# Two macaron transformer layers with expert FFNs, grouped-query and latent attention

A Trainium2 kernel in Tile, and a series of changes to it. Each change is traced through the code, then its result is given.

The input holds 16 sequences of 256 tokens, cut into `NBLK` = 8 blocks of 512 tokens that stay in SBUF as the tiles `xs[t]` through all six stages. The main loop runs 48 steps; it writes the code of step n + 1's preparation (layernorm, transpose and, for the FFN stages, gating) before the body of step n, so the tiles of `pre` and `small` overlap across steps. TensorE multiplies and transposes into two PSUM pools, `psa` with two slots of two banks and `psb` with four slots of one bank, which fill the eight banks; VectorE and ScalarE evacuate them. Each stage opens its own SBUF pool after the previous one has been closed. No semaphore is written by hand: the framework tracks reads and writes of every tile, emits the waits, and releases a slot when all accessors of its tile are done.

## The inputs

The reference program's inputs, by name, type and shape:

~~~text
L0_attn_x: float32 [16, 256, 128]
L0_attn_Wq: float32 [128, 128]
L0_attn_bq: float32 [128]
L0_attn_Wk: float32 [128, 32]
L0_attn_bk: float32 [32]
L0_attn_Wv: float32 [128, 32]
L0_attn_bv: float32 [32]
L0_attn_Wo: float32 [128, 128]
L0_attn_bo: float32 [128]
L0_ffn_gate_w: float32 [8, 128]
L0_ffn_experts_gate_up: float32 [8, 352, 128]
L0_ffn_experts_down: float32 [8, 128, 176]
L0_ffn_shared_gate_w: float32 [352, 128]
L0_ffn_shared_up_w: float32 [352, 128]
L0_ffn_shared_down_w: float32 [128, 352]
L0_ffn_shared_expert_gate_w: float32 [1, 128]
L1_attn_W_DQ: float32 [128, 32]
L1_attn_b_DQ: float32 [32]
L1_attn_W_UQ: float32 [32, 1024]
L1_attn_b_UQ: float32 [1024]
L1_attn_W_DKV: float32 [128, 32]
L1_attn_b_DKV: float32 [32]
L1_attn_W_UK: float32 [32, 1024]
L1_attn_b_UK: float32 [1024]
L1_attn_W_UV: float32 [32, 1024]
L1_attn_b_UV: float32 [1024]
L1_attn_W_QR: float32 [32, 256]
L1_attn_b_QR: float32 [256]
L1_attn_W_KR: float32 [128, 32]
L1_attn_b_KR: float32 [32]
L1_attn_W_O: float32 [1024, 128]
L1_attn_b_O: float32 [128]
L1_ffn_W1: float32 [128, 32]
L1_ffn_b1: float32 [32]
L1_ffn_W2: float32 [32, 8]
L1_ffn_b2: float32 [8]
L1_ffn_Wa: float32 [8, 128, 512]
L1_ffn_Wb: float32 [8, 512, 128]
~~~

## The kernel

This version passes the check below.

~~~python
import math
from contextlib import ExitStack
import concourse.bass as bass
import concourse.tile as tile
from concourse import mybir
from concourse.bass import ts
from concourse.masks import make_identity
from concourse._compat import with_exitstack
F32 = mybir.dt.float32
AF = mybir.ActivationFunctionType
ALU = mybir.AluOpType
AX = mybir.AxisListType
PSUM = bass.MemoryType.PSUM
P = 128
D = 128
SEQ = 256
TB = 512
NB = TB // SEQ
NTT = TB // P
NST = SEQ // P
EPS = 1e-5
E0, I0, SI0, K0 = 8, 176, 352, 2
R0 = E0 * I0 + SI0
NK0 = (R0 + P - 1) // P
H0, G0, J0, HD0 = 16, 4, 4, 8
SCALE0 = HD0 ** 0.5
H1, DK1, DR1, DC1 = 8, 128, 32, 32
SCALE1 = 1.0 / math.sqrt(DK1 + DR1)
Z1, FF1, RH1, K1 = 8, 512, 32, 3
NF1 = FF1 // P
@with_exitstack
def macaron_kernel(ctx: ExitStack, tc: tile.TileContext, a: dict, out: bass.AP):
    nc = tc.nc
    x = a["x"]
    NT = x.shape[0]
    NBLK = NT // TB
    cpool = ctx.enter_context(tc.tile_pool(name="const", bufs=1))
    small = ctx.enter_context(tc.tile_pool(name="small", bufs=3))
    pre = ctx.enter_context(tc.tile_pool(name="pre", bufs=2))
    psa = ctx.enter_context(tc.tile_pool(name="psa", bufs=2, space=PSUM))
    psb = ctx.enter_context(tc.tile_pool(name="psb", bufs=4, space=PSUM))
    def pa(shape):
        return psa.tile(shape, F32, tag="pa", name="pa")
    def pb(shape):
        return psb.tile(shape, F32, tag="pb", name="pb")
    xs = []
    for t in range(NBLK):
        xt = cpool.tile([P, NTT, D], F32, tag=f"x{t}", name=f"x{t}")
        nc.sync.dma_start(xt, x[ts(t, TB), :].rearrange("(i p) f -> p i f", p=P))
        xs.append(xt)
    def load(name, shape=None, start=0):
        src = a[name]
        t = cpool.tile(list(shape or src.shape), F32, tag=name, name=name)
        nc.gpsimd.dma_start(t[start : start + src.shape[0]], src)
        return t
    def load_rows(name):
        src = a[name]
        t = cpool.tile([P, src.shape[0]], F32, tag=name, name=name)
        nc.gpsimd.dma_start(t, src.partition_broadcast(P))
        return t
    ident = cpool.tile([P, P], F32, tag="ident", name="ident")
    make_identity(nc, ident)
    below = cpool.tile([P, E0, E0], F32, tag="below", name="below")
    nc.vector.memset(below, 0.0)
    for i in range(1, E0):
        nc.vector.memset(below[:, i, 0:i], 1.0)
    w_rt = load("w_rt")
    w_gu = cpool.tile([P, 2 * R0], F32, tag="w_gu", name="w_gu")
    for p in range(E0 // 2 + 1):
        cols = slice(p * 4 * I0, (p + 1) * 4 * I0)
        nc.gpsimd.dma_start(w_gu[:, cols], a["w_gu"][:, cols])
    w_dn = load("w_dn")
    w_q0, w_k0, w_v0, w_o0 = load("w_q0"), load("w_k0"), load("w_v0"), load("w_o0")
    b_q0, b_k0 = load("b_q0"), load("b_k0")
    b_v0, b_o0 = load_rows("b_v0"), load_rows("b_o0")
    w_r1, b_r1, w_r2, b_r2 = load("w_r1"), load("b_r1"), load("w_r2"), load_rows("b_r2")
    w_a = cpool.tile([P, Z1, FF1], F32, tag="w_a", name="w_a")
    w_b = cpool.tile([P, Z1, NF1, D], F32, tag="w_b", name="w_b")
    for e in range(Z1):
        nc.gpsimd.dma_start(w_a[:, e], a["w_a"][e])
        nc.gpsimd.dma_start(w_b[:, e], a["w_b"][e].rearrange("(f p) m -> p f m", p=P))
    w_d1, b_d1 = load("w_d1"), load("b_d1")
    w_kr, b_kr = load("w_kr"), load("b_kr")
    w_qk = cpool.tile([2 * DC1, H1 * DK1], F32, tag="w_qk", name="w_qk")
    nc.gpsimd.dma_start(w_qk[0:DC1], a["w_uq"])
    nc.gpsimd.dma_start(w_qk[DC1 : 2 * DC1], a["w_uk"])
    w_qr = load("w_qr")
    w_uv = load("w_uv", [2 * DC1, H1 * DK1], DC1)
    b_uq, b_uk, b_qr = load("b_uq"), load("b_uk"), load("b_qr")
    b_uv = load_rows("b_uv")
    w_o1, b_o1 = load("w_o1"), load_rows("b_o1")
    def transpose4(src, dst):
        pt = pb([P, NTT, P])
        for i in range(NTT):
            nc.tensor.transpose(pt[:, i, :], src[:, i, :], ident)
        nc.vector.tensor_copy(dst, pt.rearrange("p i f -> p (i f)"))
    def layernorm(t):
        xt = xs[t]
        st = small.tile([P, NTT, 6], F32, name="ln_st")
        mv = small.tile([P, NTT, 2], F32, name="ln_mv")
        for i in range(NTT):
            nc.vector.bn_stats(st[:, i, :], xt[:, i, :])
            nc.vector.bn_aggr(mv[:, i, :], st[:, i, :])
        var = small.tile([P, NTT], F32, name="ln_var")
        nc.vector.tensor_scalar(var, mv[:, :, 1], EPS, None, ALU.add)
        sd = small.tile([P, NTT], F32, name="ln_sd")
        nc.scalar.activation(sd, var, AF.Sqrt)
        y = small.tile([P, NTT], F32, name="ln_y")
        nc.vector.reciprocal(y, sd)
        z = small.tile([P, NTT], F32, name="ln_z")
        nc.vector.tensor_tensor(z, y, y, ALU.mult)
        nc.vector.tensor_tensor(z, z, var, ALU.mult)
        nc.vector.tensor_scalar(z, z, -0.5, 1.5, ALU.mult, ALU.add)
        nc.vector.tensor_tensor(y, y, z, ALU.mult)
        xn = pre.tile([P, NTT, D], F32, name="xn")
        for i in range(NTT):
            nc.vector.tensor_scalar(
                xn[:, i, :], xt[:, i, :], mv[:, i, 0:1], y[:, i : i + 1], ALU.subtract, ALU.mult
            )
        xnT = pre.tile([P, TB], F32, name="xnT")
        transpose4(xn, xnT)
        return xnT
    def softmax(dst, logits, n):
        shape = [P, n, E0]
        m = small.tile([P, n], F32, name="sm_m")
        nc.vector.tensor_reduce(m, logits, AX.X, ALU.max)
        ex = small.tile(shape, F32, name="sm_e")
        nc.vector.tensor_tensor(ex, logits, m.unsqueeze(2).to_broadcast(shape), ALU.subtract)
        nc.scalar.activation(ex, ex, AF.Exp)
        s = small.tile([P, n], F32, name="sm_s")
        nc.vector.tensor_reduce(s, ex, AX.X, ALU.add)
        nc.vector.reciprocal(s, s)
        nc.vector.tensor_tensor(dst, ex, s.unsqueeze(2).to_broadcast(shape), ALU.mult)
    def keep_top(dst, s, n, k):
        shape = [P, n, E0, E0]
        s_j = s.unsqueeze(2).to_broadcast(shape)
        s_i = s.unsqueeze(3).to_broadcast(shape)
        eq = small.tile(shape, F32, name="kt_eq")
        nc.vector.tensor_tensor(eq, s_j, s_i, ALU.is_equal)
        nc.vector.tensor_tensor(eq, eq, below.unsqueeze(1).to_broadcast(shape), ALU.mult)
        gt = small.tile(shape, F32, name="kt_gt")
        nc.vector.tensor_tensor(gt, s_j, s_i, ALU.is_gt)
        nc.vector.tensor_tensor(gt, gt, eq, ALU.add)
        rank = small.tile([P, n, E0], F32, name="kt_rank")
        nc.vector.tensor_reduce(rank, gt, AX.X, ALU.add)
        nc.vector.tensor_scalar(rank, rank, float(k), None, ALU.is_lt)
        nc.vector.tensor_tensor(dst, rank, s, ALU.mult)
    def add_half(t, yT):
        py = pb([P, NTT, D])
        for i in range(NTT):
            nc.tensor.transpose(py[:, i, :], yT[:, ts(i, P)], ident)
        nc.vector.scalar_tensor_tensor(
            xs[t].rearrange("p i f -> p (i f)"),
            py.rearrange("p i f -> p (i f)"),
            0.5,
            xs[t].rearrange("p i f -> p (i f)"),
            ALU.mult,
            ALU.add,
        )
    def moe_pre(t):
        xnT = layernorm(t)
        lg = pb([P, NTT, E0 + 1])
        for i in range(NTT):
            nc.tensor.matmul(lg[:, i, :], xnT[:, ts(i, P)], w_rt, start=True, stop=True)
        sc = small.tile([P, NTT, E0], F32, name="moe_sc")
        softmax(sc, lg[:, :, 0:E0], NTT)
        w = small.tile([P, NTT, E0], F32, name="moe_w")
        keep_top(w, sc, NTT, K0)
        ws = small.tile([P, NTT], F32, name="moe_ws")
        nc.vector.tensor_copy(ws, lg[:, :, E0])
        nc.scalar.activation(ws, ws, AF.Exp, scale=-1.0)
        nc.vector.tensor_scalar(ws, ws, 1.0, None, ALU.add)
        nc.vector.reciprocal(ws, ws)
        return xnT, w, ws
    def moe(pool, t, xnT, w, ws):
        hT = pool.tile([P, NK0, TB], F32, name="hT", bufs=2)
        def up(i):
            h = pool.tile([P, R0], F32, name="h", bufs=2)
            lhsT = xnT[:, ts(i, P)]
            for p in range(E0 // 2 + 1):
                ps = pa([P, 2, TB])
                for c in range(2):
                    nc.tensor.matmul(
                        ps[:, c, 0 : 2 * I0],
                        lhsT,
                        w_gu[:, ts(2 * p + c, 2 * I0)],
                        start=True,
                        stop=True,
                    )
                sg = pool.tile([P, 2, I0], F32, name="sg", bufs=3)
                if p < E0 // 2:
                    nc.scalar.activation(sg, ps[:, :, 0:I0], AF.Silu)
                    for c in range(2):
                        e = 2 * p + c
                        nc.vector.scalar_tensor_tensor(
                            h[:, ts(e, I0)],
                            sg[:, c, :],
                            w[:, i, e : e + 1],
                            ps[:, c, I0 : 2 * I0],
                            ALU.mult,
                            ALU.mult,
                        )
                else:
                    sgf = sg.rearrange("p c f -> p (c f)")
                    nc.scalar.activation(sgf, ps[:, 0, 0:SI0], AF.Silu)
                    nc.vector.scalar_tensor_tensor(
                        h[:, E0 * I0 : R0],
                        sgf,
                        ws[:, i : i + 1],
                        ps[:, 1, 0:SI0],
                        ALU.mult,
                        ALU.mult,
                    )
            return h
        def turn(i, h):
            for k0 in range(0, NK0, 4):
                ks = range(k0, min(k0 + 4, NK0))
                pt = pb([P, 4, P])
                for k in ks:
                    n = min(P, R0 - k * P)
                    nc.tensor.transpose(pt[0:n, k - k0, :], h[:, k * P : k * P + n], ident)
                whole = [k for k in ks if (k + 1) * P <= R0]
                dst = hT[:, k0 : k0 + len(whole), ts(i, P)]
                copy = nc.vector.tensor_copy if (k0 // 4) % 2 == 0 else nc.scalar.copy
                copy(dst, pt[:, 0 : len(whole), :])
                for k in ks:
                    if k not in whole:
                        n = R0 - k * P
                        copy(hT[0:n, k, ts(i, P)], pt[0:n, k - k0, :])
        last = None
        for i in range(NTT):
            h = up(i)
            if last is not None:
                turn(*last)
            last = (i, h)
        turn(*last)
        py = pb([P, TB])
        for k in range(NK0):
            n = min(P, R0 - k * P)
            nc.tensor.matmul(
                py, w_dn[0:n, k, :], hT[0:n, k, :], start=(k == 0), stop=(k == NK0 - 1)
            )
        yT = pool.tile([P, TB], F32, name="yT", bufs=2)
        nc.scalar.copy(yT, py)
        add_half(t, yT)
    def gqa_pre(t):
        return (layernorm(t),)
    def gqa(pool, t, xnT):
        xt = xs[t]
        nc.gpsimd.tensor_tensor(
            xt, xt, b_o0.unsqueeze(1).to_broadcast([P, NTT, D]), ALU.add
        )
        qT = pool.tile([P, TB], F32, name="qT", bufs=2)
        pq = pb([P, TB])
        nc.tensor.matmul(pq, w_q0, xnT, start=True, stop=True)
        nc.vector.tensor_scalar(qT, pq, b_q0, 1.0 / SCALE0, ALU.add, ALU.mult)
        kT = pool.tile([P, J0, TB], F32, name="kT", bufs=2)
        for j0 in range(0, J0, 2):
            pk = pa([P, 2, TB])
            for j in range(2):
                nc.tensor.matmul(pk[:, j, :], w_k0[:, j0 + j, :], xnT, start=True, stop=True)
            for j in range(2):
                nc.scalar.activation(
                    kT[:, j0 + j, :], pk[:, j, :], AF.Identity, bias=b_k0[:, j0 + j : j0 + j + 1]
                )
        v = pool.tile([P, NTT, TB], F32, name="v", bufs=2)
        for i in range(NTT):
            pv = pb([P, TB])
            nc.tensor.matmul(pv, xnT[:, ts(i, P)], w_v0, start=True, stop=True)
            nc.vector.tensor_tensor(v[:, i, :], pv, b_v0, ALU.add)
        def weights(b, g, sums):
            rows = slice(32 * g, 32 * g + 32)
            pr = []
            for st in range(NST):
                sc = pa([P, J0, SEQ])
                for j0 in range(0, J0, 2):
                    nc.tensor.matmul(
                        sc[:, j0 : j0 + 2, :],
                        qT[rows, ts(b * NST + st, P)],
                        kT[rows, j0 : j0 + 2, ts(b, SEQ)],
                        start=True,
                        stop=True,
                    )
                nm = small.tile([P, J0], F32, name="nm0", bufs=4)
                nc.vector.tensor_reduce(nm, sc, AX.X, ALU.max, negate=True)
                p = pool.tile([P, J0, SEQ], F32, name="p", bufs=4)
                for j in range(J0):
                    h = g * J0 + j
                    nc.scalar.activation(
                        p[:, j, :],
                        sc[:, j, :],
                        AF.Exp,
                        bias=nm[:, j : j + 1],
                        accum_out=sums[:, st, h : h + 1],
                    )
                pr.append(p)
            return pr
        def values(b, g, pr, po):
            rows = slice(32 * g, 32 * g + 32)
            pT = pool.tile([P, J0 * NST, SEQ], F32, name="pT", bufs=2)
            for st in range(NST):
                for half in range(2):
                    pt = pb([P, 2, NST, P])
                    for j in range(2):
                        for s in range(NST):
                            nc.tensor.transpose(
                                pt[:, j, s, :], pr[st][:, 2 * half + j, ts(s, P)], ident
                            )
                    dst = pT[:, ts(half, 4), ts(st, P)]
                    src = pt.rearrange("p j s q -> p (j s) q")
                    if half == 0:
                        nc.vector.tensor_copy(dst, src)
                    else:
                        nc.scalar.copy(dst, src)
            for n in range(J0 * NST):
                j, s = divmod(n, NST)
                nc.tensor.matmul(
                    po[rows, :],
                    v[:, b * NST + s, g * P + j * 32 : g * P + j * 32 + 32],
                    pT[:, n, :],
                    start=(n == 0),
                    stop=(n == J0 * NST - 1),
                )
        def finish(b, sums, po):
            rs = small.tile([P, NST, H0], F32, name="rs0")
            nc.vector.reciprocal(rs, sums)
            rx = small.tile([P, NST, H0, HD0], F32, name="rx0")
            nc.vector.tensor_copy(rx, rs.unsqueeze(3).to_broadcast([P, NST, H0, HD0]))
            pr = pb([P, NST, P])
            for st in range(NST):
                nc.tensor.transpose(
                    pr[:, st, :], rx[:, st].rearrange("p h d -> p (h d)"), ident
                )
            rT = pool.tile([P, SEQ], F32, name="rT", bufs=2)
            nc.scalar.copy(rT, pr.rearrange("p s q -> p (s q)"))
            oT = pool.tile([P, SEQ], F32, name="oT", bufs=2)
            nc.vector.tensor_tensor(oT, po, rT, ALU.mult)
            py = pb([P, NST, D])
            for st in range(NST):
                nc.tensor.matmul(py[:, st, :], oT[:, ts(st, P)], w_o0, start=True, stop=True)
            dst = xt[:, ts(b, NST), :]
            nc.vector.tensor_tensor(dst, dst, py, ALU.add)
        for b in range(NB):
            sums = small.tile([P, NST, H0], F32, name="sums0")
            po = pb([P, SEQ])
            last = None
            for g in range(G0):
                pr = weights(b, g, sums)
                if last is not None:
                    values(b, *last, po)
                last = (g, pr)
            values(b, *last, po)
            finish(b, sums, po)
    def zones_pre(t):
        xnT = layernorm(t)
        pooled = small.tile([P, NB], F32, name="pooled")
        nc.vector.tensor_reduce(
            pooled, xnT.rearrange("p (b s) -> p b s", b=NB), AX.X, ALU.add
        )
        ph = pb([RH1, NB])
        nc.tensor.matmul(ph, w_r1, pooled, start=True, stop=True)
        hr = small.tile([RH1, NB], F32, name="hr")
        nc.scalar.activation(hr, ph, AF.Tanh, bias=b_r1, scale=1.0 / SEQ)
        hx = small.tile([RH1, NB, P], F32, name="hx")
        nc.vector.tensor_copy(hx, hr.unsqueeze(2).to_broadcast([RH1, NB, P]))
        pl = pb([P, NB, Z1])
        for b in range(NB):
            nc.tensor.matmul(pl[:, b, :], hx[:, b, :], w_r2, start=True, stop=True)
        lg = small.tile([P, NB, Z1], F32, name="zone_lg")
        nc.vector.tensor_tensor(
            lg, pl, b_r2.unsqueeze(1).to_broadcast([P, NB, Z1]), ALU.add
        )
        sc = small.tile([P, NB, Z1], F32, name="zone_sc")
        softmax(sc, lg, NB)
        w = small.tile([P, NB, Z1], F32, name="zone_w")
        keep_top(w, sc, NB, K1)
        tot = small.tile([P, NB], F32, name="zone_tot")
        nc.vector.tensor_reduce(tot, w, AX.X, ALU.add)
        nc.vector.reciprocal(tot, tot)
        nc.vector.tensor_tensor(w, w, tot.unsqueeze(2).to_broadcast([P, NB, Z1]), ALU.mult)
        return xnT, w
    def zones(pool, t, xnT, w):
        acc = xnT
        def up(e):
            hs = []
            for f0 in range(0, NF1, 2):
                ps = pa([P, 2, TB])
                for f in range(2):
                    nc.tensor.matmul(
                        ps[:, f, :], w_a[:, e, ts(f0 + f, P)], xnT, start=True, stop=True
                    )
                h = pool.tile([P, 2, TB], F32, name="zh", bufs=6)
                nc.scalar.activation(h, ps, AF.Gelu_apprx_tanh)
                hs.append(h)
            return hs
        def down(e, hs, acc):
            pz = pb([P, TB])
            for f in range(NF1):
                nc.tensor.matmul(
                    pz, w_b[:, e, f, :], hs[f // 2][:, f % 2, :], start=(f == 0), stop=(f == NF1 - 1)
                )
            new = pool.tile([P, TB], F32, name="acc", bufs=3)
            for b in range(NB):
                nc.vector.scalar_tensor_tensor(
                    new[:, ts(b, SEQ)],
                    pz[:, ts(b, SEQ)],
                    w[:, b, e : e + 1],
                    acc[:, ts(b, SEQ)],
                    ALU.mult,
                    ALU.add,
                )
            return new
        last = None
        for e in range(Z1):
            hs = up(e)
            if last is not None:
                acc = down(*last, acc)
            last = (e, hs)
        acc = down(*last, acc)
        add_half(t, acc)
    def mla_pre(t):
        return (layernorm(t),)
    def mla(pool, t, xnT):
        xt = xs[t]
        nc.gpsimd.tensor_tensor(
            xt, xt, b_o1.unsqueeze(1).to_broadcast([P, NTT, D]), ALU.add
        )
        cT = pool.tile([2 * DC1, TB], F32, name="cT", bufs=1)
        pc = pb([2 * DC1, TB])
        nc.tensor.matmul(pc, w_d1, xnT, start=True, stop=True)
        nc.vector.tensor_scalar(cT, pc, b_d1, None, ALU.add)
        krT = pool.tile([P, TB], F32, name="krT", bufs=1)
        pkr = pb([P, TB])
        nc.tensor.matmul(pkr, w_kr, xnT, start=True, stop=True)
        nc.vector.tensor_scalar(krT, pkr, b_kr, None, ALU.add)
        qrT = pool.tile([P, 2, TB], F32, name="qrT", bufs=1)
        for n in range(2):
            pqr = pb([P, TB])
            nc.tensor.matmul(pqr, w_qr[:, ts(n, P)], cT[0:DC1, :], start=True, stop=True)
            nc.vector.tensor_scalar(qrT[:, n, :], pqr, b_qr[:, n : n + 1], None, ALU.add)
        def project(b):
            qk = []
            for r, bias in ((0, b_uq), (DC1, b_uk)):
                dst = pool.tile([P, H1, SEQ], F32, name=f"qk{r}", bufs=2)
                for h0 in range(0, H1, 4):
                    ps = pa([P, 4, SEQ])
                    for h in range(4):
                        nc.tensor.matmul(
                            ps[:, h, :],
                            w_qk[r : r + DC1, ts(h0 + h, DK1)],
                            cT[r : r + DC1, ts(b, SEQ)],
                            start=True,
                            stop=True,
                        )
                    nc.vector.tensor_tensor(
                        dst[:, h0 : h0 + 4, :],
                        ps,
                        bias[:, h0 : h0 + 4].unsqueeze(2).to_broadcast([P, 4, SEQ]),
                        ALU.add,
                    )
                qk.append(dst)
            v = pool.tile([P, NST, H1 * DK1], F32, name="v1", bufs=2)
            for s in range(NST):
                ps = pa([P, 2, TB])
                for n in range(2):
                    nc.tensor.matmul(
                        ps[:, n, :],
                        cT[DC1 : 2 * DC1, ts(b * NST + s, P)],
                        w_uv[DC1 : 2 * DC1, ts(n, TB)],
                        start=True,
                        stop=True,
                    )
                nc.vector.tensor_tensor(
                    v[:, s, :], ps.rearrange("p n f -> p (n f)"), b_uv, ALU.add
                )
            return (*qk, v)
        def weights(b, h0, qT, kT):
            sc = pa([P, 2, NST, SEQ])
            for c in range(2):
                h = h0 + c
                rows = slice(DR1 * (h % 4), DR1 * (h % 4) + DR1)
                for st in range(NST):
                    nc.tensor.matmul(
                        sc[:, c, st, :], qT[:, h, ts(st, P)], kT[:, h, :], start=True, stop=False
                    )
                    nc.tensor.matmul(
                        sc[:, c, st, :],
                        qrT[rows, h // 4, ts(b * NST + st, P)],
                        krT[rows, ts(b, SEQ)],
                        start=False,
                        stop=True,
                    )
            scf = sc.rearrange("p c s q -> p (c s) q")
            n = 2 * NST
            nm = small.tile([P, n], F32, name="nm1", bufs=4)
            nc.vector.tensor_reduce(nm, scf, AX.X, ALU.max)
            nc.vector.tensor_scalar(nm, nm, -SCALE1, None, ALU.mult)
            p = pool.tile([P, n, SEQ], F32, name="p1", bufs=3)
            sums = small.tile([P, n], F32, name="sums1", bufs=4)
            for k in range(n):
                nc.scalar.activation(
                    p[:, k, :],
                    scf[:, k, :],
                    AF.Exp,
                    bias=nm[:, k : k + 1],
                    scale=SCALE1,
                    accum_out=sums[:, k : k + 1],
                )
            nc.vector.reciprocal(sums, sums)
            for k in range(n):
                nc.vector.tensor_scalar(p[:, k, :], p[:, k, :], sums[:, k : k + 1], None, ALU.mult)
            return p
        def values(h0, p, v, oT):
            po = pb([P, 2, SEQ])
            for c in range(2):
                pt = pb([P, NST, SEQ])
                for s in range(NST):
                    for st in range(NST):
                        nc.tensor.transpose(
                            pt[:, s, ts(st, P)], p[:, c * NST + st, ts(s, P)], ident
                        )
                pT = pool.tile([P, NST, SEQ], F32, name="pT1", bufs=3)
                if c == 0:
                    nc.vector.tensor_copy(pT, pt)
                else:
                    nc.scalar.copy(pT, pt)
                for s in range(NST):
                    nc.tensor.matmul(
                        po[:, c, :],
                        v[:, s, ts(h0 + c, DK1)],
                        pT[:, s, :],
                        start=(s == 0),
                        stop=(s == NST - 1),
                    )
            nc.scalar.copy(oT[:, h0 : h0 + 2, :], po)
        for b in range(NB):
            qT, kT, v = project(b)
            oT = pool.tile([P, H1, SEQ], F32, name="oT1", bufs=1)
            last = None
            for h0 in range(0, H1, 2):
                p = weights(b, h0, qT, kT)
                if last is not None:
                    values(*last, v, oT)
                last = (h0, p)
            values(*last, v, oT)
            py = pb([P, NST, D])
            for st in range(NST):
                for h in range(H1):
                    nc.tensor.matmul(
                        py[:, st, :],
                        oT[:, h, ts(st, P)],
                        w_o1[:, h, :],
                        start=(h == 0),
                        stop=(h == H1 - 1),
                    )
            dst = xt[:, ts(b, NST), :]
            nc.vector.tensor_tensor(dst, dst, py, ALU.add)
    stages = [
        (moe_pre, moe),
        (gqa_pre, gqa),
        (moe_pre, moe),
        (zones_pre, zones),
        (mla_pre, mla),
        (zones_pre, zones),
    ]
    steps = [(s, t) for s in range(len(stages)) for t in range(NBLK)]
    ready = stages[0][0](0)
    pool_ctx = None
    for n, (s, t) in enumerate(steps):
        if t == 0:
            if pool_ctx is not None:
                pool_ctx.__exit__(None, None, None)
            pool_ctx = tc.tile_pool(name=f"stage{s}", bufs=2, reuse_waits="tile")
            pool = pool_ctx.__enter__()
        now = ready
        if n + 1 < len(steps):
            s1, t1 = steps[n + 1]
            ready = stages[s1][0](t1)
        stages[s][1](pool, t, *now)
        if s == len(stages) - 1:
            nc.sync.dma_start(out[ts(t, TB), :].rearrange("(i p) f -> p i f", p=P), xs[t])
    pool_ctx.__exit__(None, None, None)
def _layout(inputs):
    import numpy as np
    g = {k: np.asarray(v) for k, v in inputs.items()}
    f32 = np.float32
    a = {"x": g["L0_attn_x"].reshape(-1, D)}
    gu = g["L0_ffn_experts_gate_up"].reshape(E0 * 2 * I0, D)
    rows = np.concatenate([gu, g["L0_ffn_shared_gate_w"], g["L0_ffn_shared_up_w"]])
    a["w_gu"] = rows.T
    down = np.zeros((NK0 * P, D), f32)
    down[: E0 * I0] = g["L0_ffn_experts_down"].transpose(0, 2, 1).reshape(E0 * I0, D)
    down[E0 * I0 : R0] = g["L0_ffn_shared_down_w"].T
    a["w_dn"] = down.reshape(NK0, P, D).transpose(1, 0, 2)
    a["w_rt"] = np.concatenate([g["L0_ffn_gate_w"], g["L0_ffn_shared_expert_gate_w"]]).T
    a["w_q0"] = g["L0_attn_Wq"]
    a["b_q0"] = g["L0_attn_bq"].reshape(P, 1)
    wk = g["L0_attn_Wk"].reshape(D, G0, HD0)
    bk = g["L0_attn_bk"].reshape(G0, HD0)
    wv = g["L0_attn_Wv"].reshape(D, G0, HD0)
    bv = g["L0_attn_bv"].reshape(G0, HD0)
    k_w = np.zeros((D, J0, G0, J0, HD0), f32)
    k_b = np.zeros((G0, J0, HD0, J0), f32)
    v_w = np.zeros((D, G0, J0, J0, HD0), f32)
    v_b = np.zeros((G0, J0, J0, HD0), f32)
    for j in range(J0):
        k_w[:, j, :, j] = wk
        k_b[:, j, :, j] = bk
        v_w[:, :, j, j] = wv
        v_b[:, j, j] = bv
    a["w_k0"] = k_w.reshape(D, J0, P)
    a["b_k0"] = k_b.reshape(P, J0)
    a["w_v0"] = v_w.reshape(D, TB)
    a["b_v0"] = v_b.reshape(TB)
    a["w_o0"] = g["L0_attn_Wo"].reshape(J0, G0, HD0, D).transpose(1, 0, 2, 3).reshape(P, D)
    a["b_o0"] = g["L0_attn_bo"]
    a["w_r1"] = g["L1_ffn_W1"]
    a["b_r1"] = g["L1_ffn_b1"].reshape(RH1, 1)
    a["w_r2"] = g["L1_ffn_W2"]
    a["b_r2"] = g["L1_ffn_b2"]
    a["w_a"] = g["L1_ffn_Wa"]
    a["w_b"] = g["L1_ffn_Wb"]
    a["w_d1"] = np.concatenate([g["L1_attn_W_DQ"], g["L1_attn_W_DKV"]], axis=1)
    a["b_d1"] = np.concatenate([g["L1_attn_b_DQ"], g["L1_attn_b_DKV"]]).reshape(2 * DC1, 1)
    a["w_kr"] = np.tile(g["L1_attn_W_KR"], (1, 4))
    a["b_kr"] = np.tile(g["L1_attn_b_KR"], 4).reshape(P, 1)
    a["w_uq"] = g["L1_attn_W_UQ"]
    a["b_uq"] = g["L1_attn_b_UQ"].reshape(H1, DK1).T
    a["w_uk"] = g["L1_attn_W_UK"]
    a["b_uk"] = g["L1_attn_b_UK"].reshape(H1, DK1).T
    a["w_qr"] = g["L1_attn_W_QR"]
    a["b_qr"] = g["L1_attn_b_QR"].reshape(2, P).T
    a["w_uv"] = g["L1_attn_W_UV"]
    a["b_uv"] = g["L1_attn_b_UV"]
    a["w_o1"] = g["L1_attn_W_O"].reshape(H1, DK1, D).transpose(1, 0, 2)
    a["b_o1"] = g["L1_attn_b_O"]
    return {k: np.ascontiguousarray(v) for k, v in a.items()}
def kernel(**inputs):
    import concourse.bacc as _bacc
    from concourse.bass_utils import run_bass_kernel_spmd as _run
    shape = inputs["L0_attn_x"].shape
    nc = _bacc.Bacc("TRN2", target_bir_lowering=False, num_devices=1)
    arrays, args = {}, {}
    for name, arr in _layout(inputs).items():
        arrays[f"in_{name}_dram"] = arr
        args[name] = nc.dram_tensor(
            f"in_{name}_dram", arr.shape, mybir.dt.from_np(arr.dtype), kind="ExternalInput"
        ).ap()
    n = math.prod(shape[:-1])
    out = nc.dram_tensor("out_0_dram", (n, shape[-1]), F32, kind="ExternalOutput").ap()
    with tile.TileContext(nc) as tc:
        macaron_kernel(tc, args, out)
    r = _run(nc, [arrays], core_ids=[0])
    return r.results[0]["out_0_dram"].reshape(shape)
~~~

## The check

Each version is built for the chip and then run in the instruction-level simulator with its race detector on. The run must end, and the outputs must be finite and agree with the reference within bounds. A version can fail by a data race (a PSUM bank conflict among them), a semaphore race, a deadlock, NaN or inf, wrong values, a read of memory that it has not written, or a refusal by the build. The simulator fills memory that was never written with NaN and refuses most reads of bytes that still belong to an earlier tile. Tile gives a tile its slot at its first write; tiles of one tag take their slots in the order in which the code first writes them, while other ready work may be reordered; a deadlock over slots is found when the kernel is built.

## Change 1, to the kernel above

~~~diff
--- before.py
+++ after.py
@@ -119,7 +119,7 @@
             )
         xnT = pre.tile([P, TB], F32, name="xnT")
         transpose4(xn, xnT)
-        return xnT
+        return xn, xnT
     def softmax(dst, logits, n):
         shape = [P, n, E0]
         m = small.tile([P, n], F32, name="sm_m")
@@ -158,7 +158,7 @@
             ALU.add,
         )
     def moe_pre(t):
-        xnT = layernorm(t)
+        xn, xnT = layernorm(t)
         lg = pb([P, NTT, E0 + 1])
         for i in range(NTT):
             nc.tensor.matmul(lg[:, i, :], xnT[:, ts(i, P)], w_rt, start=True, stop=True)
@@ -167,8 +167,7 @@
         w = small.tile([P, NTT, E0], F32, name="moe_w")
         keep_top(w, sc, NTT, K0)
         ws = small.tile([P, NTT], F32, name="moe_ws")
-        nc.vector.tensor_copy(ws, lg[:, :, E0])
-        nc.scalar.activation(ws, ws, AF.Exp, scale=-1.0)
+        nc.scalar.activation(ws, lg[:, :, E0], AF.Exp, scale=-1.0)
         nc.vector.tensor_scalar(ws, ws, 1.0, None, ALU.add)
         nc.vector.reciprocal(ws, ws)
         return xnT, w, ws
@@ -221,12 +220,14 @@
                     nc.tensor.transpose(pt[0:n, k - k0, :], h[:, k * P : k * P + n], ident)
                 whole = [k for k in ks if (k + 1) * P <= R0]
                 dst = hT[:, k0 : k0 + len(whole), ts(i, P)]
-                copy = nc.vector.tensor_copy if (k0 // 4) % 2 == 0 else nc.scalar.copy
-                copy(dst, pt[:, 0 : len(whole), :])
+                if (k0 // 4) % 2 == 0:
+                    nc.vector.tensor_copy(dst, pt[:, 0 : len(whole), :])
+                else:
+                    nc.scalar.copy(dst, pt[:, 0 : len(whole), :])
                 for k in ks:
                     if k not in whole:
                         n = R0 - k * P
-                        copy(hT[0:n, k, ts(i, P)], pt[0:n, k - k0, :])
+                        nc.vector.tensor_copy(hT[0:n, k, ts(i, P)], pt[0:n, k - k0, :])
         last = None
         for i in range(NTT):
             h = up(i)
@@ -244,8 +245,8 @@
         nc.scalar.copy(yT, py)
         add_half(t, yT)
     def gqa_pre(t):
-        return (layernorm(t),)
-    def gqa(pool, t, xnT):
+        return layernorm(t)
+    def gqa(pool, t, xn, xnT):
         xt = xs[t]
         nc.gpsimd.tensor_tensor(
             xt, xt, b_o0.unsqueeze(1).to_broadcast([P, NTT, D]), ALU.add
@@ -352,7 +353,7 @@
             values(b, *last, po)
             finish(b, sums, po)
     def zones_pre(t):
-        xnT = layernorm(t)
+        xn, xnT = layernorm(t)
         pooled = small.tile([P, NB], F32, name="pooled")
         nc.vector.tensor_reduce(
             pooled, xnT.rearrange("p (b s) -> p b s", b=NB), AX.X, ALU.add
@@ -419,8 +420,8 @@
         acc = down(*last, acc)
         add_half(t, acc)
     def mla_pre(t):
-        return (layernorm(t),)
-    def mla(pool, t, xnT):
+        return layernorm(t)
+    def mla(pool, t, xn, xnT):
         xt = xs[t]
         nc.gpsimd.tensor_tensor(
             xt, xt, b_o1.unsqueeze(1).to_broadcast([P, NTT, D]), ALU.add
~~~

The change makes `layernorm` return `xn` beside `xnT`, passes both to `gqa` and `mla`, lets ScalarE read the gate column of `lg` directly, and sends the partial copy in `turn` through VectorE. Two things are to be checked: whether every caller of `layernorm` unpacks and forwards the pair in matching order, and whether each `lg` and `pt` slot stays held until its readers on both engines finish.

`moe_pre` and `zones_pre` unpack `xn, xnT = layernorm(t)` and still return `xnT, w, ws` and `xnT, w`. `gqa_pre` and `mla_pre` return the pair itself, and `stages[s][1](pool, t, *now)` spreads it into `gqa(pool, t, xn, xnT)` and `mla(pool, t, xn, xnT)`. All four callers agree in order. Neither body reads `xn`, so its last readers remain the transposes of `transpose4`.

`lg` has three readers: VectorE's maximum and subtraction in `softmax`, and ScalarE's `Exp`, which takes column 8 of four token groups and fills all four columns of `ws`. In `turn`, k0 = 12 has chunk 12 whole and chunk 13 with n = 1760 − 1664 = 96 rows; ScalarE copies the first and VectorE the second from one bank of `pt`.

Both slots are released only after all their accessors. The framework also serializes two engines on one bank, which prevents the collision described in the Trainium skill's page "PSUM — Partial Sum Buffer". The down matmul reads `hT[0:n, k, :]` with n = 96, exactly the rows written.

Verdict: it passes the check.

Result: the version passed the check.

## Change 2, to the kernel above

~~~diff
--- before.py
+++ after.py
@@ -36,7 +36,7 @@
     NBLK = NT // TB
     cpool = ctx.enter_context(tc.tile_pool(name="const", bufs=1))
     small = ctx.enter_context(tc.tile_pool(name="small", bufs=3))
-    pre = ctx.enter_context(tc.tile_pool(name="pre", bufs=2))
+    pre = ctx.enter_context(tc.tile_pool(name="pre", bufs=3))
     psa = ctx.enter_context(tc.tile_pool(name="psa", bufs=2, space=PSUM))
     psb = ctx.enter_context(tc.tile_pool(name="psb", bufs=4, space=PSUM))
     def pa(shape):
~~~

The change raises the `pre` pool from two buffers to three, so `xn` and `xnT` each rotate over three slots. Two things are to be checked: whether `cpool`, `small`, the larger `pre` and the largest stage pool fit together in a partition of SBUF, and whether each `xnT` keeps its slot until the stage body that receives it has made its last read.

`xn` and `xnT` each take 4 · 128 · 4 bytes = 2 KB per partition, so `pre` now takes 12 KB. `cpool` takes 95.75 KB: 16 for the x tiles, 13.75 for `w_gu`, 32 for `w_a` and `w_b`, 34 for the rest. `small` takes 16.5 KB with tiles rounded to 32 bytes. One stage pool is open at a time, and the largest is that of `mla`: `cT` 2, `krT` 2, `qrT` 4, the two `qk` tags 32, `v1` 16, `p1` 12, `pT1` 6, `oT1` 8, together 82 KB. The sum is 206.25 KB, inside the roughly 208 KiB that the Trainium skill's page "SBUF — State Buffer" gives as usable.

The loop writes the preparation of step n + 1 before the body of step n. With three slots, `xnT` of step n + 1 takes the slot of step n − 2, whose body stands earlier in the code. That slot's release depends on every accessor, including the first `down` of `zones`, which reads `xnT` as `acc`. Steps n − 1 and n keep the other two slots.

Verdict: it passes the check.

Result: the version passed the check.

## Change 3, to the kernel above

~~~diff
--- before.py
+++ after.py
@@ -425,7 +425,7 @@
         nc.gpsimd.tensor_tensor(
             xt, xt, b_o1.unsqueeze(1).to_broadcast([P, NTT, D]), ALU.add
         )
-        cT = pool.tile([2 * DC1, TB], F32, name="cT", bufs=1)
+        cT = pool.tile([2 * DC1, TB], F32, name="cT", bufs=2)
         pc = pb([2 * DC1, TB])
         nc.tensor.matmul(pc, w_d1, xnT, start=True, stop=True)
         nc.vector.tensor_scalar(cT, pc, b_d1, None, ALU.add)
~~~

The change gives the `cT` tile in `mla` two buffers where it had one. Two things are to be checked: whether the `mla` stage pool with a second `cT` still fits in SBUF beside the other open pools, and whether every read of a block's `cT`, in the `qrT` matmuls and in `project`, comes before its slot is written again.

`cT` is 512 · 4 bytes = 2 KB per partition, so its two buffers take 4 KB. The `mla` pool then holds `cT` 4, `krT` 2, `qrT` 4, the two `qk` tags 32, `v1` 16, `p1` 12, `pT1` 6 and `oT1` 8, which is 84 KB. `cpool` holds 95.75 KB, `small` 16.5 and `pre` 8, and no other stage pool is open beside it. The total is 204.25 KB, under the roughly 208 KiB usable in a partition.

One block's `cT` is written whole by `nc.vector.tensor_scalar(cT, pc, b_d1, None, ALU.add)`. It is then read by 2 matmuls for `qrT` and, in each of two `project` calls, by 16 matmuls for the `qk` tiles and 4 for `v1`: 42 reads. Block t + 1 takes the other slot, and block t + 2 is the first to want block t's again. All 42 reads stand in the body of block t, and the release that block t + 2's write waits for depends on each of them. None of them needs anything that stands after block t's body in the code.

Verdict: it passes the check.

Result: the version passed the check.

## Change 4, on top of change 1

~~~diff
--- before.py
+++ after.py
@@ -430,7 +430,7 @@
         pc = pb([2 * DC1, TB])
         nc.tensor.matmul(pc, w_d1, xnT, start=True, stop=True)
         nc.vector.tensor_scalar(cT, pc, b_d1, None, ALU.add)
-        krT = pool.tile([P, TB], F32, name="krT", bufs=1)
+        krT = pool.tile([P, TB], F32, name="krT", bufs=2)
         pkr = pb([P, TB])
         nc.tensor.matmul(pkr, w_kr, xnT, start=True, stop=True)
         nc.vector.tensor_scalar(krT, pkr, b_kr, None, ALU.add)
~~~

The change gives the `krT` tile in `mla` two buffers where it had one. Two things are to be checked: whether the reads of `krT` by the score matmuls in `weights` all finish before its slot is written for a later block, and whether the `mla` stage pool with the added `krT` buffer fits in SBUF beside `cpool`, `small` and `pre`.

`krT` is written once per block, over all 512 columns, by `nc.vector.tensor_scalar(krT, pkr, b_kr, None, ALU.add)`. Its readers are the matmuls with `krT[rows, ts(b, SEQ)]` in `weights`: 2 sequences, 4 values of `h0`, 2 of `c` and 2 of `st` make 32 per block. With two slots, block t + 1 writes the other one and block t + 2 returns to block t's. All 32 reads stand in the body of block t, before that later write in the code, and the slot's release depends on every accessor. The reads need nothing that stands after block t's body in the code, so the wait closes no circle.

A buffer of `krT` is 512 · 4 bytes = 2 KB. The `mla` pool becomes `cT` 2, `krT` 4, `qrT` 4, the two `qk` tags 32, `v1` 16, `p1` 12, `pT1` 6 and `oT1` 8: 84 KB. With `cpool` at 95.75, `small` at 16.5 and `pre` at 8 KB the sum is 204.25 KB, below the roughly 208 KiB usable per partition.

Verdict: it passes the check.

Result: the version passed the check.

## Change 5, on top of change 1

~~~diff
--- before.py
+++ after.py
@@ -613,7 +613,7 @@
     a["b_k0"] = k_b.reshape(P, J0)
     a["w_v0"] = v_w.reshape(D, TB)
     a["b_v0"] = v_b.reshape(TB)
-    a["w_o0"] = g["L0_attn_Wo"].reshape(J0, G0, HD0, D).transpose(1, 0, 2, 3).reshape(P, D)
+    a["w_o0"] = g["L0_attn_Wo"]
     a["b_o0"] = g["L0_attn_bo"]
     a["w_r1"] = g["L1_ffn_W1"]
     a["b_r1"] = g["L1_ffn_b1"].reshape(RH1, 1)
~~~

The change passes `L0_attn_Wo` to the kernel as `w_o0` in its given row order, without the reshape and transpose over `J0` and `G0`. Two things are to be checked: whether `w_o0` still loads with the shape that the matmul with `oT` in `finish` needs, and whether its rows follow the head order that `values` gives the partitions of `po` under the reference's layout.

`load("w_o0")` makes its tile from the array's own shape. The removed line splits that array into 4 · 4 · 8 = 128 rows of `D` = 128, and the matmul in `finish` contracts it with `oT[:, ts(st, P)]` over 128 partitions. Given as those 128 rows, the array fits, and every byte read has been loaded.

`values` fills `po[rows, :]` with rows from 32g, and `v_w[:, :, j, j] = wv` leaves only columns 8j to 8j + 7 of slice j nonzero. Head j of group g therefore lands on partitions 32g + 8j + d, and `rT` scales it there in the same order. The removed line reads the rows of `L0_attn_Wo` as (j, g, d), so the reference keeps this head's rows at 32j + 8g + d.

Now partition 32g + 8j + d meets row 32g + 8j + d, which belongs to head g of group j. For g = 0, j = 1, partitions 8 to 15 meet the rows of group 1, head 0. The two orders agree only where g = j, 4 heads of 16. Twelve heads pass through another head's rows, and `finish` adds a finite but wrong projection to `xt`.

Verdict: it gives wrong values.

Result: the version gave wrong values.

~~~text
output 0 (16, 256, 128): relative error 1.928e-01 (under 2e-2 is asked for); farthest at (11, 177, 119): 0.5573418140411377 for -6.4644856452941895
~~~

## Change 6, to the kernel above

~~~diff
--- before.py
+++ after.py
@@ -167,8 +167,7 @@
         w = small.tile([P, NTT, E0], F32, name="moe_w")
         keep_top(w, sc, NTT, K0)
         ws = small.tile([P, NTT], F32, name="moe_ws")
-        nc.vector.tensor_copy(ws, lg[:, :, E0])
-        nc.scalar.activation(ws, ws, AF.Exp, scale=-1.0)
+        nc.scalar.activation(ws, lg[:, :, E0], AF.Exp, scale=-1.0)
         nc.vector.tensor_scalar(ws, ws, 1.0, None, ALU.add)
         nc.vector.reciprocal(ws, ws)
         return xnT, w, ws
~~~

The change drops the VectorE copy of the gate column into `ws` and lets the ScalarE `Exp` read `lg[:, :, E0]` from PSUM directly. Two things are to be checked: whether the `lg` slot stays held, and its bank is kept free of simultaneous access, until both `softmax` and the activation have read it, and whether the activation writes every element of `ws` before the add reads it.

Four matmuls write `lg[:, i, :]`, nine columns each, into one `psb` slot of one bank. Three instructions read it: the VectorE maximum and subtraction of `softmax` on `lg[:, :, 0:E0]`, and now the ScalarE `Exp` on `lg[:, :, E0]`. The framework records all three as accessors, so the slot goes to a later `pb` tile only after the last of them. It also serializes two engines on one bank, so ScalarE's read never coincides with VectorE's; the Trainium skill's page "PSUM — Partial Sum Buffer" counts even read against read as a collision.

`lg[:, :, E0]` is one element from each of `NTT` = 4 token groups, and `ws` is `[P, NTT]`, so the activation writes all four columns before the add, ordered behind it by the dependency on `ws`, reads them. The tag `moe_ws` has three slots. Preparation runs one step ahead, so the slot needed is that of three blocks earlier, whose body stands earlier in the code. Exp(−z), plus 1, reciprocal still gives the sigmoid.

Verdict: it passes the check.

Result: the version passed the check.

## Change 7, on top of change 1

~~~diff
--- before.py
+++ after.py
@@ -434,7 +434,7 @@
         pkr = pb([P, TB])
         nc.tensor.matmul(pkr, w_kr, xnT, start=True, stop=True)
         nc.vector.tensor_scalar(krT, pkr, b_kr, None, ALU.add)
-        qrT = pool.tile([P, 2, TB], F32, name="qrT", bufs=1)
+        qrT = pool.tile([P, 2, TB], F32, name="qrT", bufs=2)
         for n in range(2):
             pqr = pb([P, TB])
             nc.tensor.matmul(pqr, w_qr[:, ts(n, P)], cT[0:DC1, :], start=True, stop=True)
~~~

The change gives the `qrT` tile in `mla` two buffers where it had one. Two things are to be checked: whether the `mla` stage pool with a second `qrT` fits in the SBUF left by `cpool`, `small` and `pre`, and whether both halves of `qrT` are written before `weights` reads them and are kept until the last such read of that block.

`qrT` is 2 · 512 · 4 bytes = 4 KB per partition, so two buffers take 8 KB. The `mla` pool becomes `cT` 2, `krT` 2, `qrT` 8, the two `qk` tags 32, `v1` 16, `p1` 12, `pT1` 6 and `oT1` 8, which is 86 KB. `cpool` takes 95.75, `small` 16.5 and `pre` 8 KB, and the previous stage's pool is closed before this one opens. The sum is 206.25 KB, under the roughly 208 KiB usable in a partition.

The loop `for n in range(2)` writes `qrT[:, 0, :]` and `qrT[:, 1, :]` over all 128 partitions, ahead of the loop over `b` that calls `weights`. There `qrT[rows, h // 4, ts(b * NST + st, P)]` takes half 0 for heads 0 to 3 and half 1 for heads 4 to 7. With 8 heads, 2 values of `st` and 2 sequences that is 32 reads per block, each depending on the write of its half. Block t + 2 is the first to reuse block t's slot, and its write waits for the release that depends on all 32.

Verdict: it passes the check.

Result: the version passed the check.
